# A change to a kernel

A Trainium2 kernel in raw Bass. Each change is traced through the code before it is run; then its result is given, and at the end why.

## The inputs

From the reference program:

~~~python
kernel_name = 'mk_xattn_ffn_d2_seqx_r8_2a8dde'
~~~

The reference program's inputs, by name, type and shape:

~~~text
x: float32 [2, 512, 128]
ctx_1024: float32 [2, 154, 128]
mask_BxS2_bk0: bool [2, 154]
L0_xattn_Wq: float32 [128, 128]
L0_xattn_bq: float32 [128]
L0_xattn_Wk: float32 [128, 128]
L0_xattn_bk: float32 [128]
L0_xattn_Wv: float32 [128, 128]
L0_xattn_bv: float32 [128]
L0_xattn_Wo: float32 [128, 128]
L0_xattn_bo: float32 [128]
L0_xattn_gamma: float32 [128]
L0_xattn_beta: float32 [128]
L0_ffn_wf: float32 [128, 128]
L0_ffn_uf: float32 [128, 128]
L0_ffn_bf: float32 [128]
L0_ffn_wi: float32 [128, 128]
L0_ffn_ui: float32 [128, 128]
L0_ffn_bi: float32 [128]
L0_ffn_wc: float32 [128, 128]
L0_ffn_uc: float32 [128, 128]
L0_ffn_bc: float32 [128]
L0_ffn_wo: float32 [128, 128]
L0_ffn_uo: float32 [128, 128]
L0_ffn_bo: float32 [128]
L0_ffn_in_c: float32 [128]
L1_xattn_Wq: float32 [128, 128]
L1_xattn_bq: float32 [128]
L1_xattn_Wkv: float32 [128, 256]
L1_xattn_bkv: float32 [256]
L1_xattn_Wo: float32 [128, 128]
L1_xattn_bo: float32 [128]
L1_ffn_Wg: float32 [128, 8]
L1_ffn_bg: float32 [8]
L1_ffn_W1: float32 [8, 128, 256]
L1_ffn_b1: float32 [8, 256]
L1_ffn_W2: float32 [8, 256, 128]
L1_ffn_b2: float32 [8, 128]
~~~

## The kernel

This version passes the check below. Parts that the changes do not touch are left out, as marked.

~~~python
from contextlib import ExitStack
import concourse.bass as bass
from concourse import mybir
P = 128
NB = 2
NJ = 4
T = NJ * P
TK = 154
KB = 32
TKP = P + KB
KR = TK - P
H = 16
HD = P // H
# ... lines 14 to 20 stand in the diff
BP = 64
EPS_LN = 1e-5
EPS_DEN = 1e-6
MASKED = -3e38
QK_SCALE = float(HD) ** -0.5
SLOTS = ((0, 0), (0, 1), (1, 0), (1, 1), (0, 2), (2, 0))
ROW_MASK = len(SLOTS) * HD
ROW_MAX = ROW_MASK + 1
ROWS_SCORE = ROW_MASK + 1
# ... lines 30 to 37 left out
AX = mybir.AxisListType
# ... lines 39 to 43 left out
R_BK0, R_BV0, R_BV1 = R_BG + E, R_BG + E + P, R_BG + E + 2 * P
N_ROWS = R_BV1 + P
# ... lines 46 to 57 stand in the diff
            return ctx.enter_context(nc.sbuf_tensor(name, shape, dt))
        bank = [ctx.enter_context(nc.psum_tensor(f"bank{i}", [P, 512], F32)) for i in range(8)]
        def sem(name):
            return ctx.enter_context(nc.semaphore(name))
# ... lines 62 to 64 left out
        mask_u = sb("mask_u", [1, NB, TKP], U8)
        mask_b = sb("mask_b", [1, NB, TKP], BF16)
# ... lines 67 to 71 left out
        row = sb("row", [P, N_ROWS])
# ... lines 73 to 81 left out
        pick_e = sb("pick_e", [3 * E, E, P], BF16)
        ident = sb("ident", [P, P])
# ... lines 84 to 92 left out
        gate1 = sb("gate1", [P, 3])
# ... lines 94 to 99 stand in the diff
        rstd = sb("rstd", [P, N_LN, NB, NJ])
        neg_mean = sb("neg_mean", [P, N_LN, NB, NJ])
        mean_rstd = sb("mean_rstd", [P, N_LN, NB, NJ])
        k0 = sb("k0", [P, NB, 2, P])
        k0_b = sb("k0_b", [P, NB, 2, P])
        k0_m = sb("k0_m", [P, NB, 2, P])
        k0_e = sb("k0_e", [P, NB, 2, P])
# ... lines 107 to 111 left out
        a_f = sb("a_f", [P, NB, T])
        q_m = sb("q_m", [P, NB, T])
        q_e = sb("q_e", [P, NB, T])
# ... lines 115 to 117 left out
        r_t = sb("r_t", [P, NB, NJ, P])
# ... lines 119 to 121 left out
        g_act = sb("g_act", [P, NB, 3, T])
# ... lines 123 to 125 left out
        cell = y_t[:].rearrange("p b j d -> p b (j d)")
# ... lines 127 to 130 left out
        s_n = a_n
# ... lines 132 to 154 stand in the diff
        e_n = z_n
        e_f = z_f
        e_h = sb("e_h", [P, NB, T], F32R)
# ... lines 158 to 169 left out
        hit2w = sb("hit2w", [P, NB, NJ, E])
# ... lines 171 to 183 stand in the diff
        ld_ctx = sem("ld_ctx")
        ld_row = sem("ld_row")
        ld_col = sem("ld_col")
        ld_mask = sem("ld_mask")
# ... lines 188 to 206 left out
        mask_ready = sem("mask_ready")
# ... lines 208 to 223 left out
        k_stacked = [sem(f"k_stacked{b}") for b in range(NB)]
# ... lines 225 to 256 left out
        q_stacked = [sem(f"q_stacked{b}") for b in range(NB)]
        score_mm = sem("score_mm")
        max_taken = sem("max_taken")
        nm_parts = sem("nm_parts")
        nm_tr = sem("nm_tr")
        nm_f_ready = sem("nm_f_ready")
# ... lines 263 to 270 stand in the diff
        o_f_ready = sem("o_f_ready")
# ... lines 272 to 285 left out
        comb_tr = sem("comb_tr")
        comb_f_ready = sem("comb_f_ready")
        comb_b_mm = sem("comb_b_mm")
        comb_b_ready = sem("comb_b_ready")
# ... lines 290 to 295 left out
        y_mm = sem("y_mm")
        y_f_ready = sem("y_f_ready")
        y_tr = sem("y_tr")
        res_ready = sem("res_ready")
# ... lines 300 to 316 stand in the diff
            for b in range(NB):
                sp.dma_start(x_t[:, b], x[b].rearrange("(p j) d -> p j d", j=NJ)).then_inc(ld_x[b], 16)
            sp.dma_start(row[:], rows.partition_broadcast(P)).then_inc(ld_row, 16)
# ... lines 320 to 325 left out
            sp.wait_ge(mask_ready, 1)
# ... lines 327 to 357 left out
        def _(pool):
            steps = [0]
            def link(ins):
                steps[0] += 1
                ins.then_inc(pool_step, 1)
                pool.wait_ge(pool_step, steps[0])
# ... lines 364 to 370 left out
            def rstd_of(n, b):
                k = n * NB + b
                pool.wait_ge(var_ready, k + 1)
                link(pool.tensor_tensor(rstd[:, n, b], vare[:, n, b], m_half[:], ALU.pow))
                pool.tensor_tensor(mean_rstd[:, n, b], neg_mean[:, n, b], rstd[:, n, b], ALU.mult)\
                    .then_inc(rstd_ready, 1)
            def weight_lo(k):
                pool.wait_ge(w_hi, k + 1)
                w, h, lo = (w1_s, w1_h, w1_l) if k < 4 else (w2_s, w2_h, w2_l)
# ... lines 380 to 394 left out
            pool.tensor_tensor(k_part[:, :, 2], k_r1[:], k_part[:, :, 1], ALU.subtract).then_inc(k_parts, 1)
            for b in range(NB):
                rstd_of(LN_R, b)
            for b in range(NB):
                rstd_of(LN_X1, b)
# ... lines 400 to 417 stand in the diff
            pool.wait_ge(w_lo, 4)
# ... lines 419 to 432 left out
            pool.tensor_tensor(b2_part[:, 2], b2_r[:], b2_part[:, 1], ALU.subtract).then_inc(b2_ready, 1)
            for k in range(4, 8):
                weight_lo(k)
            def hidden_lo(b, e):
                for c in range(HC):
# ... lines 438 to 441 left out
                    if g >= NH:
# ... lines 443 to 449 stand in the diff
                hidden_lo(0, e)
# ... lines 451 to 453 left out
        def _(act):
            act.dma_start(ctx_t[:, :, 0:TK], ctxt).then_inc(ld_ctx, 16)
            act.dma_start(wc_s[:], w_ctx).then_inc(ld_ctx, 16)
            act.dma_start(col[:], cols).then_inc(ld_col, 16)
            act.dma_start(mask_u[:, :, 0:TK], mask).then_inc(ld_mask, 16)
            def copy_out(src, dst, ready, n, done):
                act.wait_ge(ready, n)
                nc.scalar.activation(dst, src, ACT.Copy).then_inc(done, 1)
# ... lines 462 to 512 left out
            nc.scalar.activation(uo_half[:], wf_s[:, 7 * P:8 * P], ACT.Copy, scale=0.5).then_inc(uo_ready, 1)
# ... lines 514 to 516 left out
            for b in range(NB):
# ... lines 518 to 523 stand in the diff
                    if step == 0 and g == 2:
                        copy_out(bank[7][:], z_f[:, 1], z_tr, 2, z_f_ready)
# ... lines 526 to 537 left out
            def max_out(b, k):
# ... lines 539 to 558 stand in the diff
                    nc.scalar.activation(e_f[:, b], first, ACT.Copy).then_inc(e_f_ready, 1)
                elif piece == T_GATE:
# ... lines 561 to 574 stand in the diff
                    g = n * HC + c
                    act.wait_ge(h1_mm, g + 1)
                    if g >= NH:
                        act.wait_ge(y_mm, (g - NH) // HC + 1)
                        n_pool, n_dve = lo_counts(g - NH + 1)
                        act.wait_ge(hid_lo_pool, n_pool)
                        if n_dve:
                            act.wait_ge(hid_lo_dve, n_dve)
                    v = e * HC + c
                    nc.scalar.activation(hid[:, g % NH], bank[RING[g % 4]][:], ACT.Relu,
                                         bias=col[:, C_B1 + v:C_B1 + v + 1], scale=1.0).then_inc(hid_full, 1)
            def hidden_hi(n):
# ... lines 587 to 615 stand in the diff
                for j in range(NJ):
                    last = pe.transpose(dst[:, j * P:(j + 1) * P], src[:, j], ident[:])
# ... lines 618 to 640 left out
            def numerator(b):
# ... lines 642 to 647 left out
                for j in range(NJ):
                    o = bank[4 + b][:, j * P:(j + 1) * P]
                    pe.matmul(o, a_f[:, b, j * P:(j + 1) * P], ident[:], start=j == 0, stop=False,
                              skip_group_check=True)
# ... lines 652 to 697 left out
            for b in range(NB):
                pe.matmul(bank[b][:], uo_half[:], cell[:, 1], start=False, stop=True).then_inc(h_mm, 1)
# ... lines 700 to 706 left out
            for b in range(NB):
                pe.wait_ge(s_ready, b + 1)
                pe.wait_ge(s_ready_act, b + 1)
# ... lines 710 to 746 stand in the diff
                if i < HG:
                    last = pe.matmul(o[:], k_stack[BP * b:BP * b + ROWS_ALL, hq * HG + i, 0:P],
                                     q_stack[BP * b:BP * b + ROWS_ALL, hq * HG + i], start=True, stop=True)
                else:
                    for g in range(HG):
# ... lines 752 to 787 stand in the diff
                    pe.wait_ge(o_f_ready, b + 1)
                    for j in range(NJ):
                        last = pe.matmul(second[:, j * P:(j + 1) * P], o_f[:, b, j * P:(j + 1) * P],
                                         w3_s[:, P:2 * P], start=True, stop=True)
                    last.then_inc(att1_mm, 1)
                elif piece == T_IN:
                    pe.wait_ge(e_ready, b + 1)
                    transposes(first, e_n[:, b], e_tr)
                elif piece == T_GATE:
                    pe.wait_ge(e_f_ready, b + 1)
                    for j in range(NJ):
                        last = pe.matmul(second[:, j * E:(j + 1) * E], e_f[:, b, j * P:(j + 1) * P],
                                         w3_s[:, 2 * P:2 * P + E], start=True, stop=True)
                    last.then_inc(logit_mm, 1)
                elif piece == T_COMB:
                    pe.wait_ge(comb_ready, b + 1)
                    pe.wait_ge(e_l_ready, b + 1)
                    comb_ps = first[0:3 * E, 0:T // 2].bitcast(BF16)
                    for j in range(NJ):
                        last = pe.transpose(comb_ps[:, j * P:(j + 1) * P], comb_part[:, b, j], ident_b[:])
                    last.then_inc(comb_tr, 1)
            def comb_spread(n):
                b, e = divmod(n, E)
                if e == 0:
# ... lines 812 to 818 stand in the diff
                if e == 0:
                    pe.wait_ge(e_l_ready, b + 1)
# ... lines 821 to 827 stand in the diff
                    wh, wl = w1_h[:, e, c * P:(c + 1) * P], w1_l[:, e, c * P:(c + 1) * P]
                    pe.matmul(o, wh, e_h[:, b], start=True, stop=False)
                    pe.matmul(o, wh, e_l[:, b], start=False, stop=False)
# ... lines 831 to 837 stand in the diff
                        pe.matmul(y, b2_part[:, k], comb_f[:, b], start=k == 0, stop=False)
                for c in range(HC):
                    g = n * HC + c
                    pe.wait_ge(hid_hi[c], n + 1)
                    n_pool, n_dve = lo_counts(g + 1)
                    pe.wait_ge(hid_lo_pool, n_pool)
                    if n_dve:
                        pe.wait_ge(hid_lo_dve, n_dve)
# ... lines 846 to 849 left out
                last.then_inc(y_mm, 1)
# ... lines 851 to 893 stand in the diff
                    comb_spread(n + 1)
# ... lines 895 to 898 left out
        def _(dve):
            steps = [0]
            def link(ins):
                steps[0] += 1
                ins.then_inc(dve_step, 1)
                dve.wait_ge(dve_step, steps[0])
            def ln_stats(n, b, src):
# ... lines 906 to 912 left out
                dve.tensor_scalar(vare[:, n, b], mv[:, n, b, :, 1], EPS_LN, None, ALU.add).then_inc(var_ready, 1)
# ... lines 914 to 920 left out
            def by_tile(ap):
                return ap.rearrange("p (j d) -> p j d", j=NJ)
            dve.memset(ctx_t[:, :, TK:TKP], 0.0).then_inc(pad_ready, 1)
            dve.memset(eps_den[:], EPS_DEN).then_inc(eps_ready, 1)
# ... lines 925 to 931 stand in the diff
            for g in range(HG):
                last = dve.tensor_copy(ctx_rep[:, :, g], ctx_t[:, :, P:TKP])
# ... lines 934 to 936 left out
# ... lines 937 to 949 stand in the diff
                dve.tensor_tensor(k0_b[:, b, 0], bank[b][:, 0:P], row[:, R_BK0:R_BK0 + P], ALU.add)
# ... lines 951 to 954 left out
                dve.tensor_tensor(v0[:, b, 1, 0:P], bank[2 + b][:, P:2 * P], row[:, R_BV0:R_BV0 + P],
                                  ALU.add).then_inc(v0_ready, 1)
            def keys_phi(b):
                dve.wait_ge(k0_exp, b + 1)
                dve.scalar_tensor_tensor(out=k0[:, b], in0=k0_b[:, b], scalar=1.0, in1=k0_e[:, b],
                                         op0=ALU.add, op1=ALU.max).then_inc(k0_ready, 1)
# ... lines 961 to 967 left out
            def reciprocal(b):
                dve.wait_ge(den_ready, b + 1)
                dve.reciprocal(rden[:, b], den[:, b]).then_inc(rden_ready, 1)
# ... lines 971 to 994 left out
            dve.tensor_scalar(c0_half[:], col[:, C_INC:C_INC + 1], 0.5, None, ALU.mult).then_inc(gate_c_ready, 1)
# ... lines 996 to 1004 stand in the diff
                                                scalar=mv[:, LN_R, 0, j, 0:1], in1=gamma[:, j],
                                                op0=ALU.subtract, op1=ALU.mult)
# ... lines 1007 to 1035 left out
            for b in range(NB):
                dve.wait_ge(h_tr, b + 1)
                dve.tensor_tensor(x2[:, b], by_tile(bank[6 + b][:]), x1[:, b], ALU.add).then_inc(x2_ready, 1)
# ... lines 1039 to 1042 left out
            for b in range(NB):
# ... lines 1044 to 1046 left out
                dve.tensor_copy(q_part[:, b, 0], q1[:, b]).then_inc(q_parts, 1)
                dve.wait_ge(q_parts, 3 * b + 1)
                link(dve.tensor_tensor(q_r1[:, b], q1[:, b], q_part[:, b, 0], ALU.subtract))
# ... lines 1050 to 1090 stand in the diff
                    dve.tensor_tensor(x3[:, b], by_tile(second[:]), x2_bo[:, b], ALU.add).then_inc(x3_ready, 1)
                    dve.wait_ge(x3_ready, b + 1)
                    ln_stats(LN_X3, b, x3[:, b])
                elif piece == T_IN:
                    ln_apply(LN_X3, b, x3, e_n).then_inc(e_ready, 1)
# ... lines 1096 to 1131 left out
            def hidden(n):
                for c in range(HC):
# ... lines 1134 to 1136 left out
                    dve.wait_ge(comb_b_ready, n + 1)
                    dve.tensor_tensor(h, h, comb_b[:, n % NCB], ALU.mult).then_inc(weighted, 1)
                    if c == 0:
                        dve.wait_ge(weighted, g + 1)
                        dve.tensor_copy(hid_h[:, g % NH], h).then_inc(hid_hi[0], 1)
            def hidden_lo(n):
                if not lo_on_pool(n % E, 1):
                    g = n * HC + 1
                    dve.wait_ge(hid_hi[1], n + 1)
                    dve.tensor_tensor(hid_l[:, g % NH], hid[:, g % NH], hid_h[:, g % NH].bitcast(F32),
# ... lines 1147 to 1165 stand in the diff
def kernel(**inputs):
# ... lines 1167 to 1193 left out
    for name, v in laid.items():
        v = np.ascontiguousarray(v)
        arrays[f"in_{name}"] = v
        args.append(nc.dram_tensor(f"in_{name}", v.shape, mybir.dt.from_np(v.dtype), kind="ExternalInput").ap())
    args.append(nc.dram_tensor("out_x", (NB, T, P), F32, kind="ExternalOutput").ap())
# ... lines 1199 to 1201 left out
~~~

## The check

Each version is built for the chip and then run in the instruction-level simulator with its race detector on. The run must end, and the outputs must be finite and agree with the reference within bounds. A version can fail by a data race, a semaphore race, a deadlock, NaN or inf, wrong values, a read of memory that it has not written, or a refusal by the build. The simulator fills memory that was never written with NaN and refuses most reads of bytes that still belong to an earlier tile. The race detector takes semaphore waits and drains, with what follows from them, as order. Queue order serves between TensorE's matmuls and transposes, except in the row-tile case below; on another engine it does not order a compute instruction's write after an earlier compute instruction's read, whatever the distance. It also counts as data races, when nothing orders them, two engines on one PSUM bank and 32-partition quadrant, reads included; two matmuls from different row tiles of one tiling mode into one bank and quadrant; and two Pool instructions in which different Q7 cores both read or both write the same 16 partitions, the cores being counted from each operand's start partition. A wait on an engine's compute instruction covers its earlier compute instructions. Most reads of SBUF or PSUM bytes last written under another tensor's name are refused, padding included.

## Change 1, to the kernel above

~~~diff
--- before.py
+++ after.py
@@ -14,7 +14,6 @@
 HG = 4
 HQ = H // HG
 GW = 32
-HQA = GW // (HD + 1)
 HALVES = ((0, 9), (9, 7))
 E = 8
 HC = 2
@@ -46,12 +45,15 @@
 LN_X, LN_R, LN_X1, LN_X2, LN_X3 = range(5)
 N_LN = 5
 NJ_DVE = 2
-T_OUT, T_NORM, T_PROJ, T_IN, T_GATE, T_COMB = range(6)
-TAIL_UNITS = (3, 6, 9, 13, 16)
-TAIL_PE = {0: T_OUT, 1: T_NORM, 2: T_PROJ, 4: T_IN, 5: T_GATE, 7: T_COMB}
-TAIL_ACT = {1: T_PROJ, 4: T_IN, 5: T_GATE, 7: T_COMB}
-TAIL_DVE = {0: T_NORM, 2: T_PROJ, 3: T_IN, 5: T_GATE}
-TAIL_LN = 3
+T_NORM0, T_NORM1, T_NORM2, T_NORM3, T_TURN, T_PROJ, T_IN, T_GATE, T_COMB = range(9)
+TAIL_UNITS = {6: T_NORM0, 7: T_NORM1, 8: T_NORM2, 9: T_NORM3, 11: T_TURN, 13: T_PROJ, 16: T_IN, 18: T_GATE}
+TAIL_PE = {0: (T_NORM0, T_NORM1), 1: (T_NORM2, T_NORM3), 2: (T_TURN,), 3: (T_PROJ,), 5: (T_IN,), 6: (T_GATE,),
+           7: (T_COMB,)}
+TAIL_ACT = {2: (T_PROJ,), 5: (T_IN,), 6: (T_GATE,), 7: (T_COMB,)}
+TAIL_DVE = {0: (T_NORM0, T_NORM1), 1: (T_NORM2, T_NORM3), 3: (T_PROJ,), 4: (T_IN,), 6: (T_GATE,)}
+TAIL_LN = 4
+LN_X3_UNIT = 13
+LAG = 4
 def two_blocks(nc, x, ctxt, mask, w_ctx, w_l0, w_ffn, w_l1, cols, rows, w1, w2, b2, out):
     with ExitStack() as ctx:
         def sb(name, shape, dt=F32):
@@ -94,6 +96,7 @@
         c0_half = sb("c0_half", [P, 1])
         eps_den = sb("eps_den", [P, 1])
         v_done = sb("v_done", [1, 1])
+        o_done = sb("o_done", [1, 1])
         stats = sb("stats", [P, N_LN, NB, NJ, 6])
         mv = sb("mv", [P, N_LN, NB, NJ, 2])
         vare = sb("vare", [P, N_LN, NB, NJ])
@@ -132,23 +135,28 @@
         s_f = a_f
         q1 = q_m
         q_r1 = q_e
-        q_part = sb("q_part", [P, NB, 3, T], BF16)
+        hid_h = sb("hid_h", [P, NB * 3, T], F32R)
+        hid_l = sb("hid_l", [P, NB * 3, T], F32R)
+        q_part = g_act[:, 0].bitcast(BF16).rearrange("p s (b t) -> p b s t", b=NB)
         q_stack = sb("q_stack", [P, H, T], BF16)
-        k1 = sb("k1", [P, NB, TKP])
-        k_r1 = sb("k_r1", [P, NB, TKP])
-        k_part = sb("k_part", [P, NB, 3, TKP], BF16)
+        k1 = g_act[:, 0, 1, 0:NB * TKP].rearrange("p (b k) -> p b k", b=NB)
+        k_r1 = g_act[:, 0, 2, 0:NB * TKP].rearrange("p (b k) -> p b k", b=NB)
+        k_part = g_act[:, 1, 1].bitcast(BF16)[:, 0:NB * 3 * TKP].rearrange("p (b s k) -> p b s k", b=NB, s=3)
         k_stack = sb("k_stack", [P, H, TKP], BF16)
         v1 = k0_m
-        v_a = sb("v_a", [P, NB, H, GW])
-        v_b = sb("v_b", [P, NB, HQ, HG * GW])
+        v1f = k0_e
+        v_a = sb("v_a", [P, NB, HQ, HG, HG * GW], F32R)
+        v_b = sb("v_b", [P, NB, HQ, HG * GW], F32R)
         nmax = sb("nmax", [P, NB, NJ, H])
         nm_r1 = sb("nm_r1", [P, NB, NJ, H])
         nm_part = [sb(f"nm_part{k}", [P, NB, NJ, 3, n], BF16) for k, (_, n) in enumerate(HALVES)]
         nm_f = [sb(f"nm_f{k}", [3 * n, T], BF16) for k, (_, n) in enumerate(HALVES)]
-        o_ev = (q_m, q_e)
         NPR = NB * 3
         prob = g_act[:].rearrange("p s g t -> p (s g) t")
-        rsum = sb("rsum", [P, NB, NJ, H])
+        prob_h, prob_l = hid_h, hid_l
+        o_ev = ((q_m[:, 0], q_m[:, 1], q_e[:, 0], q_e[:, 1]), (a_f[:, 0], a_f[:, 1], cell[:, 0], cell[:, 1]))
+        o_sum = r_t[:].rearrange("p b j d -> p b (j d)").rearrange("p b (q n d) -> p b q n d", q=HQ, d=HD)
+        rsum = sb("rsum", [P, NB, HQ, NJ * HG])
         o_t = z_n
         o_f = z_f
         x3 = r_t
@@ -171,13 +179,11 @@
         comb = sb("comb", [P, NB, NJ, E])
         comb_r = sb("comb_r", [P, NB, NJ, E])
         comb_part = sb("comb_part", [P, NB, NJ, 3, E], BF16)
-        comb_f = sb("comb_f", [3 * E, NB, T], BF16)
+        comb_f = k0[0:3 * E].rearrange("p b c d -> p (b c d)").bitcast(BF16).rearrange("p (b t) -> p b t", b=NB)
         NCB = 3
         comb_b = w1_s[:].rearrange("p e h -> p (e h)")[:, 0:NCB * T].rearrange("p (n t) -> p n t", t=T)
         NH = NPR
         hid = prob
-        hid_h = sb("hid_h", [P, NH, T], F32R)
-        hid_l = sb("hid_l", [P, NH, T], F32R)
         y_f = q_m
         res = x1
         ld_x = [sem(f"ld_x{b}") for b in range(NB)]
@@ -263,8 +269,14 @@
         nm_stacked = [[sem(f"nm_stacked{b}_{k}") for k in range(2)] for b in range(NB)]
         st_mm = sem("st_mm")
         prob_ready = sem("prob_ready")
+        prob_hi_act = sem("prob_hi_act")
+        prob_hi_dve = sem("prob_hi_dve")
+        prob_lo_pool = sem("prob_lo_pool")
+        prob_lo_dve = sem("prob_lo_dve")
         pv_mm = sem("pv_mm")
         o_ev_ready = sem("o_ev_ready")
+        o_normed = sem("o_normed")
+        o_summed = sem("o_summed")
         o_turned = sem("o_turned")
         o_ready = sem("o_ready")
         o_tr = sem("o_tr")
@@ -300,17 +312,50 @@
         stored = sem("stored")
         UPB = H + HQ
         UNITS = [(hq, i) for hq in range(HQ) for i in range(HG + 1)]
+        UNITS_ALL = NB * UPB
         RING = (0, 1, 6, 7)
-        PAIR = ((4, 5), (2, 3))
-        MAX_GROUPS = [[(g, min(3, h0 + n - g)) for g in range(h0, h0 + n, 3)] for h0, n in HALVES]
-        NG = NJ * sum(len(m) for m in MAX_GROUPS)
-        def head_col(hq):
-            return (HD + 1) * (hq % HQA)
+        PV = (4, 5)
+        TB = (2, 3)
+        XP = ((4, 5), (2, 3))
+        GROUPS = [(b, k, j, g, min(3, h0 + n - g)) for b in range(NB) for k, (h0, n) in enumerate(HALVES)
+                  for j in range(NJ) for g in range(h0, h0 + n, 3)]
+        END = [[sum(v[:2] <= (b, k) for v in GROUPS) for k in range(2)] for b in range(NB)]
+        ITEMS = []
+        for n in range(END[0][0], len(GROUPS)):
+            ITEMS.append(n)
+            for b in range(NB):
+                for k in range(2):
+                    if n + 1 == END[b][k] + 2:
+                        ITEMS.append((b, k))
+        ITEMS.append((1, 1))
+        ALONE = 7
+        PER_UNIT = {u: 2 if u % 3 == 2 else 1 for u in range(UNITS_ALL)}
+        def items_after(u):
+            lo = ALONE + sum(PER_UNIT[v] for v in range(u)) if u >= 0 else 0
+            return range(lo, min(len(ITEMS), lo + (PER_UNIT[u] if u >= 0 else ALONE)))
+        def bank_of(n):
+            return RING[n % 4] if n < END[0][0] else TB[ITEMS.index(n) % 2]
+        def hi_on_act(u):
+            b, n = divmod(u, UPB)
+            return n % 5 != 4 if b == 0 else n % 2 == 0
+        def p_lo_on_pool(u):
+            b, n = divmod(u, UPB)
+            return n % 5 != 3 if b == 0 else n % 5 not in (1, 3)
+        def hi_counts(n):
+            at = [hi_on_act(u) for u in range(n)]
+            return sum(at), n - sum(at)
+        def p_lo_counts(n):
+            at = [p_lo_on_pool(u) for u in range(n)]
+            return sum(at), n - sum(at)
         def lo_on_pool(e, c):
             return c == 0 or e % 2 == 0
         def lo_counts(n):
             at = [lo_on_pool(v // HC % E, v % HC) for v in range(n)]
             return sum(at), n - sum(at)
+        def wait_both(engine, sem_a, sem_b, counts):
+            for s_, n in zip((sem_a, sem_b), counts):
+                if n:
+                    engine.wait_ge(s_, n)
         block = ctx.enter_context(nc.Block())
         @block.sync
         def _(sp):
@@ -400,18 +445,20 @@
             pool.wait_ge(v_pad, 1)
             for b in range(NB):
                 pool.wait_ge(v1_ready, b + 1)
-                for hq in range(HQ):
-                    c0 = head_col(hq)
-                    s = slice(hq * HG * HD, (hq + 1) * HG * HD)
-                    link(pool.tensor_tensor(v_a[:, b, hq * HG:(hq + 1) * HG, c0:c0 + HD],
-                                            v1[:, b, 0, s].rearrange("p (g d) -> p g d", d=HD),
-                                            row[:, R_BV1 + s.start:R_BV1 + s.stop].rearrange("p (g d) -> p g d", d=HD),
-                                            ALU.add))
-                    for g in range(HG):
-                        q = slice(KB * g, KB * g + KB)
-                        f = slice((hq * HG + g) * HD, (hq * HG + g + 1) * HD)
-                        link(pool.tensor_tensor(v_b[q, b, hq, GW * g + c0:GW * g + c0 + HD], v1[q, b, 1, f],
-                                                row[q, R_BV1 + f.start:R_BV1 + f.stop], ALU.add))
+                bv = row[:, R_BV1:R_BV1 + P].rearrange("p (o d) -> p o d", o=1).broadcast_to([P, 2, P])
+                link(pool.tensor_tensor(v1f[:, b], v1[:, b], bv, ALU.add))
+                for g in range(HG):
+                    whole = v1f[:, b, 0].rearrange("p (q g d) -> p q g d", g=HG, d=HD)[:, :, g]
+                    hi = v_a[:, b, :, g, GW * g:GW * g + HD]
+                    link(pool.tensor_copy(hi, whole))
+                    link(pool.tensor_tensor(v_a[:, b, :, g, GW * g + HD + 1:GW * g + 2 * HD + 1], whole,
+                                            hi.bitcast(F32), ALU.subtract))
+                    q = slice(KB * g, KB * g + KB)
+                    whole = v1f[q, b, 1].rearrange("p (q g d) -> p q g d", g=HG, d=HD)[:, :, g]
+                    hi = v_b[q, b, :, GW * g:GW * g + HD]
+                    link(pool.tensor_copy(hi, whole))
+                    link(pool.tensor_tensor(v_b[q, b, :, GW * g + HD + 1:GW * g + 2 * HD + 1], whole,
+                                            hi.bitcast(F32), ALU.subtract))
             pool.memset(v_done[:], 0.0).then_inc(v_ready, 1)
             for k in range(0, 4):
                 weight_lo(k)
@@ -443,7 +490,20 @@
                         pool.wait_ge(y_mm, (g - NH) // HC + 1)
                     pool.tensor_tensor(hid_l[:, g % NH], hid[:, g % NH], hid_h[:, g % NH].bitcast(F32),
                                        ALU.subtract).then_inc(hid_lo_pool, 1)
-            rstd_of(LN_X3, 0)
+            for u in range(UNITS_ALL):
+                if u == UPB + LN_X3_UNIT:
+                    rstd_of(LN_X3, 0)
+                if not p_lo_on_pool(u):
+                    continue
+                n_act, n_dve = hi_counts(u + 1)
+                if hi_on_act(u):
+                    pool.wait_ge(prob_hi_act, n_act)
+                else:
+                    pool.wait_ge(prob_hi_dve, n_dve)
+                if u >= NPR:
+                    pool.wait_ge(pv_mm, u - NPR + 1)
+                pool.tensor_tensor(prob_l[:, u % NPR], prob[:, u % NPR], prob_h[:, u % NPR].bitcast(F32),
+                                   ALU.subtract).then_inc(prob_lo_pool, 1)
             for e in range(E):
                 if e == TAIL_LN:
                     rstd_of(LN_X3, 1)
@@ -518,6 +578,8 @@
                 normalise(LN_X1, b, lambda b, j: x1[:, b, j], z_n, z_ready_act)
                 if b == 0:
                     copy_out(bank[6][:], z_f[:, 0], z_tr, 1, z_f_ready)
+            for b in range(NB):
+                act.wait_ge(k_stacked[b], 16 * (len(SLOTS) + 2))
             for step in range(NB):
                 bias = gate0 if step == 0 else gate1
                 for g in range(3):
@@ -539,20 +601,26 @@
                 n = 3 * HALVES[k][1]
                 if b == 1:
                     act.wait_ge(nm_stacked[0][k], 16)
-                copy_out(bank[2 + k][0:n, 0:T // 2].bitcast(BF16), nm_f[k][:], nm_tr, 2 * b + k + 1, nm_f_ready)
-            def exps(b, n):
-                u = b * UPB + n
+                src = bank[TB[ITEMS.index((b, k)) % 2]]
+                copy_out(src[0:n, 0:T // 2].bitcast(BF16), nm_f[k][:], nm_tr, 2 * b + k + 1, nm_f_ready)
+            def exps(u):
                 act.wait_ge(st_mm, u + 1)
                 if u >= NPR:
-                    act.wait_ge(pv_mm, u - NPR + 1)
+                    wait_both(act, prob_lo_pool, prob_lo_dve, p_lo_counts(u - NPR + 1))
                 nc.scalar.activation(prob[:, u % NPR], bank[RING[u % 4]][:], ACT.Exp).then_inc(prob_ready, 1)
+            def prob_hi(u):
+                if hi_on_act(u):
+                    act.wait_ge(prob_ready, u + 1)
+                    if u >= NPR:
+                        act.wait_ge(pv_mm, u - NPR + 1)
+                    nc.scalar.activation(prob_h[:, u % NPR], prob[:, u % NPR], ACT.Copy).then_inc(prob_hi_act, 1)
+            def group_out(m):
+                b, hq = divmod(m, HQ)
+                act.wait_ge(pv_mm, b * UPB + (hq + 1) * (HG + 1))
+                nc.scalar.activation(o_ev[b][hq], bank[PV[m % 2]][:], ACT.Copy).then_inc(o_ev_ready, 1)
             def tail(b, piece):
-                first, second = (bank[i][:] for i in PAIR[b])
-                if piece == T_OUT:
-                    act.wait_ge(pv_mm, (b + 1) * UPB)
-                    nc.scalar.activation(o_ev[0][:, b], first, ACT.Copy)
-                    nc.scalar.activation(o_ev[1][:, b], second, ACT.Copy).then_inc(o_ev_ready, 1)
-                elif piece == T_PROJ:
+                first = bank[TB[0]][:]
+                if piece == T_PROJ:
                     copy_out(first, o_f[:, b], o_tr, b + 1, o_f_ready)
                 elif piece == T_IN:
                     copy_out(first, e_h[:, b], e_tr, b + 1, e_h_ready)
@@ -561,14 +629,14 @@
                     act.wait_ge(gap_ready, b + 1)
                     nc.scalar.activation(gap_e[:, b], gap[:, b], ACT.Exp).then_inc(gap_exp, 1)
                 elif piece == T_COMB:
-                    copy_out(bank[PAIR[b][0]][0:3 * E, 0:T // 2].bitcast(BF16), comb_f[:, b], comb_tr, b + 1,
+                    copy_out(bank[TB[0]][0:3 * E, 0:T // 2].bitcast(BF16), comb_f[:, b], comb_tr, b + 1,
                              comb_f_ready)
             def spread_comb(n):
                 b = n // E
                 act.wait_ge(comb_b_mm, n + 1)
                 if n >= NCB:
                     act.wait_ge(weighted, (n - NCB + 1) * HC)
-                nc.scalar.activation(comb_b[:, n % NCB], bank[PAIR[b][1]][:], ACT.Copy).then_inc(comb_b_ready, 1)
+                nc.scalar.activation(comb_b[:, n % NCB], bank[XP[b][1]][:], ACT.Copy).then_inc(comb_b_ready, 1)
             def hidden(n):
                 b, e = divmod(n, E)
                 for c in range(HC):
@@ -587,29 +655,33 @@
                 g = n * HC + 1
                 act.wait_ge(weighted, g + 1)
                 nc.scalar.activation(hid_h[:, g % NH], hid[:, g % NH], ACT.Copy).then_inc(hid_hi[1], 1)
-            for k in range(2):
-                max_out(0, k)
-            for n in range(UPB):
-                exps(0, n)
-            for k in range(2):
-                max_out(1, k)
-            for n in range(UPB):
-                if n in TAIL_UNITS:
-                    tail(0, TAIL_UNITS.index(n))
-                exps(1, n)
+            act.wait_ge(q_stacked[1], 16 * (len(SLOTS) + 1))
+            for u in range(-1, UNITS_ALL + LAG + 1):
+                if 0 <= u < UNITS_ALL:
+                    exps(u)
+                if 0 <= u - 1 < UNITS_ALL:
+                    prob_hi(u - 1)
+                if u < UNITS_ALL:
+                    for i in items_after(u):
+                        if isinstance(ITEMS[i], tuple):
+                            max_out(*ITEMS[i])
+                m, late = divmod(u - LAG - 1, HG + 1)
+                if late == HG and m >= 0:
+                    group_out(m)
+                if u - UPB in TAIL_UNITS:
+                    tail(0, TAIL_UNITS[u - UPB])
             tail(0, T_COMB)
-            tail(1, T_OUT)
             for n in range(NB * E + 1):
                 if n < NB * E:
                     spread_comb(n)
                     hidden(n)
-                    if n in TAIL_ACT:
-                        tail(1, TAIL_ACT[n])
                 if n >= 1:
                     hidden_hi(n - 1)
-                if n >= 1 and n % E == 2 and n > E:
-                    copy_out(bank[PAIR[0][0]][:], y_f[:, 0], y_mm, E, y_f_ready)
-            copy_out(bank[PAIR[1][0]][:], y_f[:, 1], y_mm, NB * E, y_f_ready)
+                for k in TAIL_ACT.get(n, ()):
+                    tail(1, k)
+                if n == E + 2:
+                    copy_out(bank[XP[0][0]][:], y_f[:, 0], y_mm, E, y_f_ready)
+            copy_out(bank[XP[1][0]][:], y_f[:, 1], y_mm, NB * E, y_f_ready)
         @block.tensor
         def _(pe):
             def transposes(dst, src, done):
@@ -710,37 +782,42 @@
                 transposes(bank[2 + b], s_n[:, b], s_tr)
                 pe.wait_ge(s_f_ready, b + 1)
                 pe.matmul(bank[4 + b][:], w3_s[:, 0:P], s_f[:, b], start=True, stop=True).then_inc(q1_mm, 1)
-            def scores(b, ring):
-                n = b * NG
-                for k, groups in enumerate(MAX_GROUPS):
-                    for j in range(NJ):
-                        for h0, nh in groups:
-                            m = n - b * NG
-                            if m >= len(ring):
-                                pe.wait_ge(max_taken, n - len(ring) + 1)
-                            for i in range(nh):
-                                last = pe.matmul(bank[ring[m % len(ring)]][:, i * TK:(i + 1) * TK],
-                                                 q_stack[BP * b:BP * b + ROWS_SCORE, h0 + i, j * P:(j + 1) * P],
-                                                 k_stack[BP * b:BP * b + ROWS_SCORE, h0 + i, 0:TK],
-                                                 start=True, stop=True)
-                            last.then_inc(score_mm, 1)
-                            n += 1
-                            yield None
+            def scores(n):
+                b, _, j, h0, nh = GROUPS[n]
+                for i in range(nh):
+                    last = pe.matmul(bank[bank_of(n)][:, i * TK:(i + 1) * TK],
+                                     q_stack[BP * b:BP * b + ROWS_SCORE, h0 + i, j * P:(j + 1) * P],
+                                     k_stack[BP * b:BP * b + ROWS_SCORE, h0 + i, 0:TK], start=True, stop=True)
+                last.then_inc(score_mm, 1)
             def max_turn(b, k):
                 pe.wait_ge(nm_parts, 2 * b + k + 1)
-                h0, n = HALVES[k]
-                nm_ps = bank[2 + k][0:3 * n, 0:T // 2].bitcast(BF16)
+                nm_ps = bank[TB[ITEMS.index((b, k)) % 2]][0:3 * HALVES[k][1], 0:T // 2].bitcast(BF16)
                 for j in range(NJ):
                     last = pe.transpose(nm_ps[:, j * P:(j + 1) * P], nm_part[k][:, b, j], ident_b[:])
                 last.then_inc(nm_tr, 1)
-            def st(b, n):
-                u = b * UPB + n
+            def item(i):
+                if i >= 2:
+                    before = ITEMS[i - 2]
+                    if isinstance(before, tuple):
+                        pe.wait_ge(nm_f_ready, 2 * before[0] + before[1] + 1)
+                    else:
+                        pe.wait_ge(max_taken, before + 1)
+                it = ITEMS[i]
+                if isinstance(it, tuple):
+                    max_turn(*it)
+                else:
+                    if it == END[0][1]:
+                        pe.wait_ge(q_stacked[1], 16 * (len(SLOTS) + 1))
+                        pe.wait_ge(k_stacked[1], 16 * (len(SLOTS) + 2))
+                    scores(it)
+            def st(u):
+                b, n = divmod(u, UPB)
                 hq, i = UNITS[n]
                 pe.wait_ge(nm_stacked[b][0], 16)
-                if min(hq * HG + i, H - 1) >= HALVES[1][0] or hq * HG + HG > HALVES[1][0]:
+                if hq * HG + (i if i < HG else HG - 1) >= HALVES[1][0]:
                     pe.wait_ge(nm_stacked[b][1], 16)
                 if u < 4:
-                    pe.wait_ge(max_taken, NG)
+                    pe.wait_ge(max_taken, END[0][0])
                 else:
                     pe.wait_ge(prob_ready, u - 3)
                 o = bank[RING[u % 4]]
@@ -752,36 +829,37 @@
                         last = pe.matmul(o[KB * g:KB * g + KB], k_stack[BP * b:BP * b + ROWS_ALL, hq * HG + g, P:TKP],
                                          q_stack[BP * b:BP * b + ROWS_ALL, hq * HG + g], start=True, stop=True)
                 last.then_inc(st_mm, 1)
-            def pv(b, n):
-                u = b * UPB + n
+            def pv(u):
+                b, n = divmod(u, UPB)
                 hq, i = UNITS[n]
-                o = bank[PAIR[b][hq // HQA]]
-                pe.wait_ge(prob_ready, u + 1)
-                if n == 0 and b == 0:
+                m = b * HQ + hq
+                o = bank[PV[m % 2]]
+                if u == 0:
                     pe.wait_ge(v_ready, 1)
                     pe.wait_ge(q_parts, 3 * NB)
-                if i < HG:
-                    last = pe.matmul(o[GW * i:GW * i + GW], v_a[:, b, hq * HG + i], prob[:, u % NPR],
-                                     start=hq % HQA == 0, stop=False, skip_group_check=True)
-                else:
-                    last = pe.matmul(o[:], v_b[:, b, hq], prob[:, u % NPR], start=False,
-                                     stop=hq % HQA == HQA - 1 or hq == HQ - 1, skip_group_check=True)
+                if i == 0 and m >= 2:
+                    pe.wait_ge(o_ev_ready, m - 1)
+                wait_both(pe, prob_hi_act, prob_hi_dve, hi_counts(u + 1))
+                wait_both(pe, prob_lo_pool, prob_lo_dve, p_lo_counts(u + 1))
+                for part in (prob_h, prob_l):
+                    last = pe.matmul(o[:], v_a[:, b, hq, i] if i < HG else v_b[:, b, hq], part[:, u % NPR],
+                                     start=i == 0 and part is prob_h, stop=i == HG and part is prob_l)
                 last.then_inc(pv_mm, 1)
-            LAG = 3
-            def attend(b, n):
-                if n < UPB:
-                    st(b, n)
-                if n >= LAG:
-                    pv(b, n - LAG)
             def tail(b, piece):
-                first, second = (bank[i] for i in PAIR[b])
-                if piece == T_OUT:
-                    pe.wait_ge(o_ev_ready, b + 1)
-                    for k, dst in enumerate((first, second)):
-                        for j in range(NJ):
-                            last = pe.transpose(dst[:, j * P:(j + 1) * P], o_ev[k][:, b, j * P:(j + 1) * P], ident[:])
+                first, second = (bank[i] for i in TB)
+                if piece <= T_NORM3:
+                    hq = piece - T_NORM0
+                    pe.wait_ge(o_ev_ready, b * HQ + hq + 1)
+                    if b == 0 and hq == 0:
+                        pe.wait_ge(max_taken, len(GROUPS))
+                        pe.wait_ge(nm_f_ready, 2 * NB)
+                    if hq >= 2:
+                        pe.wait_ge(o_summed, b * HQ + hq - 1)
+                    for j in range(NJ):
+                        last = pe.transpose(bank[TB[hq % 2]][:, j * P:(j + 1) * P],
+                                            o_ev[b][hq][:, j * P:(j + 1) * P], ident[:])
                     last.then_inc(o_turned, 1)
-                elif piece == T_NORM:
+                elif piece == T_TURN:
                     pe.wait_ge(o_ready, b + 1)
                     transposes(first, o_t[:, b], o_tr)
                 elif piece == T_PROJ:
@@ -812,7 +890,7 @@
                     pe.wait_ge(comb_f_ready, b + 1)
                 else:
                     pe.wait_ge(comb_b_ready, n)
-                pe.matmul(bank[PAIR[b][1]][:], pick_e[:, e], comb_f[:, b], start=True, stop=True)\
+                pe.matmul(bank[XP[b][1]][:], pick_e[:, e], comb_f[:, b], start=True, stop=True)\
                   .then_inc(comb_b_mm, 1)
             def up(n):
                 b, e = divmod(n, E)
@@ -821,7 +899,7 @@
                 for c in range(HC):
                     g = n * HC + c
                     if g == 0:
-                        pe.wait_ge(prob_ready, NB * UPB)
+                        pe.wait_ge(prob_ready, UNITS_ALL)
                     if g >= 4:
                         pe.wait_ge(hid_full, g - 3)
                     o = bank[RING[g % 4]][:]
@@ -831,7 +909,7 @@
                     pe.matmul(o, wl, e_h[:, b], start=False, stop=True).then_inc(h1_mm, 1)
             def down(n):
                 b, e = divmod(n, E)
-                y = bank[PAIR[b][0]][:]
+                y = bank[XP[b][0]][:]
                 if e == 0:
                     pe.wait_ge(b2_ready, 1)
                     for k in range(3):
@@ -851,43 +929,33 @@
             def y_turn(b):
                 pe.wait_ge(y_f_ready, b + 1)
                 for j in range(NJ):
-                    last = pe.transpose(bank[PAIR[b][1]][:, j * P:(j + 1) * P], y_f[:, b, j * P:(j + 1) * P], ident[:])
+                    last = pe.transpose(bank[XP[b][1]][:, j * P:(j + 1) * P], y_f[:, b, j * P:(j + 1) * P], ident[:])
                 last.then_inc(y_tr, 1)
             pe.wait_ge(q_stacked[0], 16 * (len(SLOTS) + 1))
             pe.wait_ge(k_stacked[0], 16 * (len(SLOTS) + 2))
             pe.wait_ge(x2_ready, NB)
-            half = NJ * len(MAX_GROUPS[0])
-            for m, _ in enumerate(scores(0, RING)):
-                if m == half + 3:
-                    max_turn(0, 0)
-            max_turn(0, 1)
-            pe.wait_ge(nm_f_ready, 2)
-            pe.wait_ge(q_stacked[1], 16 * (len(SLOTS) + 1))
-            pe.wait_ge(k_stacked[1], 16 * (len(SLOTS) + 2))
-            other = scores(1, PAIR[1])
-            for n in range(UPB + LAG):
-                attend(0, n)
-                next(other, None)
-                if n % 5 == 4:
-                    next(other, None)
-            for _ in other:
-                pass
-            pe.wait_ge(max_taken, 2 * NG)
-            max_turn(1, 0)
-            max_turn(1, 1)
-            pe.wait_ge(nm_f_ready, 4)
-            for n in range(UPB + LAG):
-                attend(1, n)
-                if n in TAIL_UNITS:
-                    tail(0, TAIL_UNITS.index(n))
+            for n in range(END[0][0]):
+                if n >= 4:
+                    pe.wait_ge(max_taken, n - 3)
+                scores(n)
+            for u in range(-1, UNITS_ALL + LAG):
+                if 0 <= u < UNITS_ALL:
+                    st(u)
+                if u >= LAG:
+                    pv(u - LAG)
+                if u < UNITS_ALL:
+                    for i in items_after(u):
+                        item(i)
+                if u - UPB in TAIL_UNITS:
+                    tail(0, TAIL_UNITS[u - UPB])
             tail(0, T_COMB)
             pe.wait_ge(w_lo, 8)
             comb_spread(0)
             for n in range(NB * E + 2):
                 if n < NB * E:
                     up(n)
-                if n in TAIL_PE:
-                    tail(1, TAIL_PE[n])
+                for k in TAIL_PE.get(n, ()):
+                    tail(1, k)
                 if n >= 2:
                     down(n - 2)
                 if n + 1 < NB * E:
@@ -925,7 +993,7 @@
             dve.memset(v0[:, :, :, P:P + 1], 1.0)
             dve.memset(ones_b[:], 1.0)
             link(dve.memset(mask_b[:], MASKED))
-            link(dve.memset(v_a[:], 0.0))
+            link(dve.memset(v_a[:].bitcast(F32), 0.0))
             dve.wait_ge(ld_x[0], 16)
             ln_stats(LN_X, 0, x_t[:, 0])
             dve.wait_ge(ld_ctx, 32)
@@ -937,13 +1005,14 @@
             dve.wait_ge(ld_col, 16)
             dve.tensor_scalar(bq0_1[:], col[:, C_BQ0:C_BQ0 + 1], 1.0, None, ALU.add)
             dve.tensor_scalar(bq0_neg[:], col[:, C_BQ0:C_BQ0 + 1], -1.0, None, ALU.mult).then_inc(bq0_ready, 1)
-            link(dve.memset(v_b[:], 0.0))
-            for hq in range(HQ):
-                c = head_col(hq) + HD
-                dve.memset(v_a[:, :, hq * HG:(hq + 1) * HG, c:c + 1], 1.0)
-                for g in range(HG):
-                    last = dve.memset(v_b[KB * g:KB * g + KB, :, hq, GW * g + c:GW * g + c + 1], 1.0)
+            link(dve.memset(v_b[:].bitcast(F32), 0.0))
+            for g in range(HG):
+                dve.memset(v_a[:, :, :, g, GW * g + HD:GW * g + HD + 1].bitcast(F32), 1.0)
+                last = dve.memset(v_b[KB * g:KB * g + KB, :, :, GW * g + HD:GW * g + HD + 1].bitcast(F32), 1.0)
             last.then_inc(v_pad, 1)
+            dve.wait_ge(ld_mask, 16)
+            dve.tensor_scalar(mask_b[:, :, 0:TK], mask_u[:, :, 0:TK], MASKED, None, ALU.mult)\
+               .then_inc(mask_ready, 1)
             dve.wait_ge(ld_row, 16)
             def keys_values(b):
                 dve.wait_ge(ctx_a_mm, b + 1)
@@ -996,9 +1065,6 @@
             for b in range(NB):
                 dve.wait_ge(att0_mm, b + 1)
                 ln_stats(LN_R, b, by_tile(bank[4 + b][:]))
-            dve.wait_ge(ld_mask, 16)
-            dve.tensor_scalar(mask_b[:, :, 0:TK], mask_u[:, :, 0:TK], MASKED, None, ALU.mult)\
-               .then_inc(mask_ready, 1)
             gamma = row[:, R_GAMMA:R_GAMMA + P].rearrange("p (o d) -> p o d", o=1).broadcast_to([P, NJ, P])
             for j in range(NJ):
                 last = dve.scalar_tensor_tensor(out=r_t[:, 0, j], in0=bank[4][:, j * P:(j + 1) * P],
@@ -1050,41 +1116,56 @@
                 dve.tensor_copy(q_part[:, b, 1], q_r1[:, b]).then_inc(q_parts, 1)
                 dve.wait_ge(q_parts, 3 * b + 2)
                 dve.tensor_tensor(q_part[:, b, 2], q_r1[:, b], q_part[:, b, 1], ALU.subtract).then_inc(q_parts, 1)
-            def maxima(b, ring):
-                n = b * NG
-                for k, groups in enumerate(MAX_GROUPS):
-                    for j in range(NJ):
-                        for h0, nh in groups:
-                            dve.wait_ge(score_mm, n + 1)
-                            src = bank[ring[(n - b * NG) % len(ring)]][:, 0:nh * TK]
-                            dve.tensor_reduce(nmax[:, b, j, h0:h0 + nh], src.rearrange("p (h k) -> p h k", k=TK),
-                                              AX.X, ALU.max, negate=True).then_inc(max_taken, 1)
-                            n += 1
+            def maximum(n):
+                b, k, j, h0, nh = GROUPS[n]
+                dve.wait_ge(score_mm, n + 1)
+                src = bank[bank_of(n)][:, 0:nh * TK]
+                dve.tensor_reduce(nmax[:, b, j, h0:h0 + nh], src.rearrange("p (h k) -> p h k", k=TK),
+                                  AX.X, ALU.max, negate=True).then_inc(max_taken, 1)
+                if n + 1 == END[b][k]:
                     h0, nh = HALVES[k]
                     whole, rest, part = nmax[:, b, :, h0:h0 + nh], nm_r1[:, b, :, h0:h0 + nh], nm_part[k][:, b]
-                    dve.wait_ge(max_taken, n)
+                    dve.wait_ge(max_taken, n + 1)
                     link(dve.tensor_copy(part[:, :, 0], whole))
                     link(dve.tensor_tensor(rest, whole, part[:, :, 0], ALU.subtract))
                     link(dve.tensor_copy(part[:, :, 1], rest))
                     dve.tensor_tensor(part[:, :, 2], rest, part[:, :, 1], ALU.subtract).then_inc(nm_parts, 1)
+            def prob_hi(u):
+                if not hi_on_act(u):
+                    dve.wait_ge(prob_ready, u + 1)
+                    if u >= NPR:
+                        dve.wait_ge(pv_mm, u - NPR + 1)
+                    dve.tensor_copy(prob_h[:, u % NPR], prob[:, u % NPR]).then_inc(prob_hi_dve, 1)
+            def prob_lo(u):
+                if not p_lo_on_pool(u):
+                    n_act, n_dve = hi_counts(u + 1)
+                    if hi_on_act(u):
+                        dve.wait_ge(prob_hi_act, n_act)
+                    else:
+                        dve.wait_ge(prob_hi_dve, n_dve)
+                    if u >= NPR:
+                        dve.wait_ge(pv_mm, u - NPR + 1)
+                    dve.tensor_tensor(prob_l[:, u % NPR], prob[:, u % NPR], prob_h[:, u % NPR].bitcast(F32),
+                                      ALU.subtract).then_inc(prob_lo_dve, 1)
             def tail(b, piece):
-                first, second = (bank[i] for i in PAIR[b])
-                if piece == T_NORM:
-                    dve.wait_ge(o_turned, b + 1)
-                    view = [t[:].rearrange("p (j g c) -> p j g c", j=NJ, g=HG) for t in (first, second)]
-                    for hq in range(HQ):
-                        c = head_col(hq) + HD
-                        last = dve.reciprocal(rsum[:, b, :, hq * HG:(hq + 1) * HG], view[hq // HQA][:, :, :, c])
-                    link(last)
-                    for j in range(NJ):
-                        for hq in range(HQ):
-                            c0 = head_col(hq)
-                            dst = o_t[:, b, j, hq * HG * HD:(hq + 1) * HG * HD].rearrange("p (g d) -> p g d", d=HD)
-                            last = dve.tensor_tensor(dst, view[hq // HQA][:, j, :, c0:c0 + HD],
-                                                     rsum[:, b, j, hq * HG:(hq + 1) * HG]
-                                                     .rearrange("p (g o) -> p g o", o=1)
-                                                     .broadcast_to([P, HG, HD]), ALU.mult)
-                    last.then_inc(o_ready, 1)
+                first, second = (bank[i] for i in TB)
+                if piece <= T_NORM3:
+                    hq = piece - T_NORM0
+                    dve.wait_ge(o_turned, b * HQ + hq + 1)
+                    view = bank[TB[hq % 2]][:].rearrange("p (n c) -> p n c", c=GW)
+                    dve.tensor_copy(o_sum[:, b, hq], view[:, :, HD + 1:2 * HD + 1])
+                    link(dve.reciprocal(rsum[:, b, hq], view[:, :, HD]))
+                    dve.tensor_tensor(o_sum[:, b, hq], view[:, :, 0:HD], o_sum[:, b, hq], ALU.add)\
+                       .then_inc(o_summed, 1)
+                    dve.wait_ge(o_summed, b * HQ + hq + 1)
+                    f = slice(hq * HG * HD, (hq + 1) * HG * HD)
+                    dve.tensor_tensor(o_t[:, b, :, f].rearrange("p j (g d) -> p j g d", d=HD),
+                                      o_sum[:, b, hq].rearrange("p (j g) d -> p j g d", j=NJ),
+                                      rsum[:, b, hq].rearrange("p (j g o) -> p j g o", j=NJ, o=1)
+                                      .broadcast_to([P, NJ, HG, HD]), ALU.mult).then_inc(o_normed, 1)
+                    if piece == T_NORM3:
+                        dve.wait_ge(o_normed, (b + 1) * HQ)
+                        dve.memset(o_done[:], 0.0).then_inc(o_ready, 1)
                 elif piece == T_PROJ:
                     dve.wait_ge(att1_mm, b + 1)
                     dve.wait_ge(x2_bo_ready, b + 1)
@@ -1147,19 +1228,28 @@
                                       ALU.subtract).then_inc(hid_lo_dve, 1)
             def finish(b):
                 dve.wait_ge(y_tr, b + 1)
-                dve.tensor_tensor(res[:, b], by_tile(bank[PAIR[b][1]][:]), x3[:, b], ALU.add).then_inc(res_ready, 1)
+                dve.tensor_tensor(res[:, b], by_tile(bank[XP[b][1]][:]), x3[:, b], ALU.add).then_inc(res_ready, 1)
             dve.tensor_copy(iota_f[:], iota_u[:])
-            maxima(0, RING)
-            maxima(1, PAIR[1])
-            for k in range(T_COMB):
-                tail(0, k)
+            for n in range(END[0][0]):
+                maximum(n)
+            for u in range(-1, UNITS_ALL + 1):
+                if 0 <= u < UNITS_ALL:
+                    prob_hi(u)
+                if u >= 1:
+                    prob_lo(u - 1)
+                if u < UNITS_ALL:
+                    for i in items_after(u):
+                        if not isinstance(ITEMS[i], tuple):
+                            maximum(ITEMS[i])
+                if u - UPB in TAIL_UNITS:
+                    tail(0, TAIL_UNITS[u - UPB])
             for n in range(NB * E + 1):
                 if n < NB * E:
                     hidden(n)
                 if n >= 1:
                     hidden_lo(n - 1)
-                if n in TAIL_DVE:
-                    tail(1, TAIL_DVE[n])
+                for k in TAIL_DVE.get(n, ()):
+                    tail(1, k)
                 if n == E + 3:
                     finish(0)
             finish(1)
~~~

### Trace

1. The diff, in its order.
 - Constants: `HQA` goes. The tail pieces become nine, with `TAIL_UNITS` a dict of units, `LAG = 4`, `LN_X3_UNIT = 13`, `TAIL_LN = 4`.
 - Buffers: `o_done` is new. `q_part`, `k1`, `k_r1`, `k_part` become views of `g_act`, `comb_f` a view of `k0`, `v1f = k0_e`. `v_a` grows to [P,2,4,4,128] F32R. `prob_h`/`prob_l` are `hid_h`/`hid_l`. `o_ev` is in `q_m`, `q_e`, `a_f`, `cell`, and `o_sum` in `r_t`.
 - Semaphores: `prob_hi_*`, `prob_lo_*`, `o_normed`, `o_summed`.
 - Banks: ring 0,1,6,7; `PV` 4,5; `TB` 2,3; `XP` for the FFN.
 - Pool: new value split and a probability low-part loop.
 - ACT: waits on `k_stacked` and `q_stacked[1]`, high parts, `group_out`.
 - PE: `item`, new `st`, `pv` and norm turns.
 - DVE: `mask_ready` moves earlier; `maximum`, `prob_hi`, `prob_lo`, four norm pieces.

2. Space. `v_a` goes from 4096 to 16384 bytes per partition, +12288. Removed are `q_part` 6144, `k1` and `k_r1` 2560, `k_part` 1920, `comb_f` 2048: 12672. `rsum` stays 512 bytes. The total does not grow, beyond the tiny `o_done` with its alignment.

3. View shapes. `g_act[:, 0]` as BF16 is [P,3,1024], split into two b of 512. `k1` takes 320 of 512 floats. `k_part` takes 960 of 1024 halves. `comb_f` takes 24 partitions of 512 floats, 1024 halves. All fit, and names stay those of the owners, so no read crosses a tensor name.

4. Do the gates overwrite `k_part` before its DMA? ACT waits for both `k_stacked[b]` at 16*8 before the first gate. Does that wait hang? The mask DMA needs `mask_ready`, which formerly came after `att0_mm`. It now needs only `ld_mask`, issued early by ACT. Pool makes `k_parts` before `rstd_of(LN_R, ...)`, ahead of the gates. The SP order at 327 to 357 is left out; nothing printed places a q copy ahead of a k copy.

5. Does `exps` overwrite `q_part`? ACT waits `q_stacked[1]`. `q_stacked[0]` is awaited by PE before `st`, and `exps` waits `st_mm`. Closed.

6. Values. `v1f` overwrites `k0_e`, which DVE reads in `keys_phi`. Pool has by then passed `rstd_of(LN_X1, b)`, whose `var_ready` comes from later DVE instructions. Each Pool write is a `link`, so shifted core ranges are ordered too. Columns for head g: high at 32g..32g+7, one at 32g+8, low at 32g+9..32g+16; the rest is zero from the linked memsets. `v_pad` covers the ones. The F32R bytes holding 0.0 and 1.0 are exact. The Trainium skill does not say whether a memset through a F32 view is refused.

7. Groups. `END` is [[12,24],[36,48]]. `ITEMS` has 40 entries: (0,0) at 2, (0,1) at 15, (1,0) at 28, (1,1) at 39. Seven run at u=-1, then 1,1,2 per unit; 33 more end at u=24. `st(11)` needs (0,1), issued at u=6. `st(20)` needs (1,0), issued at u=16. `st(31)` is the first of b=1 to need (1,1), issued at u=24. Each need is met earlier in PE order.

8. Banks 2 and 3 during items. `item(i)` waits for the reader of item i-2: `max_taken` or `nm_f_ready`. That also orders the change from row tile 0 to 64. Items 0 and 1 follow the s transposes, whose ACT copies PE awaited by `s_f_ready`. T_NORM0 of b=0 waits `max_taken` 48 and `nm_f_ready` 4.

9. Attention loop, u=10. PE `st(10)` waits `prob_ready` 7. `pv(6)` needs high and low of 6: ACT iteration 7 or DVE iteration 6, and Pool or DVE iteration 7. ACT `exps(10)` waits low parts through 4. `prob_hi(9)` waits `pv_mm` 4, done in PE iteration 7. DVE `prob_lo(9)` needs ACT's iteration 10 high part, which waits only on older work. No cycle. In u=-1 the chain `maximum(11)`, `nm_parts` 1, `max_turn`, `nm_f_ready` 1, item 4 also closes.

10. Slot reuse. `prob` slot u%6 is rewritten after low part u-6, which followed high part u-6. `prob_h` and `prob_l` are rewritten after `pv_mm` u-5, and `pv` waited for both parts. Last: u=39 is high on DVE (n=19 odd) and low on Pool (19%5=4); the counts match. `hidden(0)` follows `group_out(7)`, which waited `pv_mm` 40, so every old reader of the shared slots is finished.

11. PV banks. Group m ends at `pv(5m+4)`, in PE iteration 5m+8, and `group_out(m)` runs at ACT iteration 5m+9. Group m+2 first waits `o_ev_ready` m+1. Start and stop occur once per group, with full 128-row operands. `group_out(7)` is at u=44, the final ACT iteration; `comb_spread(0)` into bank 5 waits `comb_f_ready`, a later ACT instruction. `down(0)` into bank 4 comes after too.

12. Normalising. A turned bank holds (j g) 16 blocks of 32. `rsum` [P,16] and `o_sum` [P,16,8] index alike. `link` on the reciprocal covers the preceding copy, and `o_summed` orders the last multiply. The add has only one PSUM input. Bank reuse for hq 2 and 3 waits `o_summed` of hq-2. `x3`, in the same bytes, follows `o_ready`, after `o_normed` 4(b+1).

13. Tail of b=0: turn at 31, projection at 33, Pool `rstd_of` before unit 33, T_IN at 36, gate at 38. Pool blocks on DVE iteration 33, whose needs are low parts up to 32. DVE takes low 32 itself (n=12, 12%5=2 is Pool's: corrected in step 14).

14. Low 32 belongs to Pool, which does it before the `rstd_of` at 33; DVE has none there. PE iteration 33 needs low 29, also earlier. `exps(33)` needs low 27. Closed.

15. Tail of b=1. PE n=1 T_NORM2 waits `o_summed` 5, from DVE n=0. PE n=2 T_TURN waits DVE n=1, which uses hidden 2 and 3 only. DVE n=3 projection feeds Pool's e=4 `rstd_of`; ACT `hidden(4)` needs low 0 to 2 and 3 by then. T_IN DVE 4, PE/ACT 5; gate 6 on all; comb 7. `comb_spread(8)` into bank 3 waits `comb_f_ready` 2. Pool's earlier `weight_lo` calls need `w_hi` 8, and the printed ACT and DVE code from attention onward issues none, so those lie before it.

16. `o_ev[1]` in `a_f` and `cell`: the printed readers, the numerator, q1 and h matmuls, are over. Other aliases of these in left-out lines cannot be judged.

17. Weighing. No fault was found. The riskiest new access is `exps` and the gates writing `g_act` over the parts DMAs read, closed by `act.wait_ge(k_stacked[b], ...)` and `act.wait_ge(q_stacked[1], ...)`. Remaining doubt lies in hidden aliases, SP order and build rules for F32R memsets. The forecast is a pass.

Verdict before the run: it passes the check (chance of passing: 75 in 100).

### Result

The version passed the check.

## Why change 1 passed

A near version failed with a data race:

~~~text
PsumBankConflict: PSUM bank conflict (core 0): Activation READ(bank3) and the earlier PE WRITE(bank3) both use PSUM bank 3, partitions 0-31, and nothing orders them: the earlier instruction is PE instruction #324 and engine Activation is only synchronized with PE instructions through #313.
Prior Instruction I-1597 :  PE Matmult out=[dt.float32@bank3_set+384:[[512, 128], [1, 128]]] in=[dt.float32@ident_set:[[128, 128], [1, 128]], dt.float32@q_m_set+896:[[1024, 128], [1, 128]]] start_tensor_calc=True stop_tensor_calc=True is_transpose=True tile_size=(128, 128) tile_position=(0, 0)  update:S[o_turned]++1
[cut]
~~~

From that version to this one:

~~~diff
--- before.py
+++ after.py
@@ -47,5 +47,5 @@
 NJ_DVE = 2
 T_NORM0, T_NORM1, T_NORM2, T_NORM3, T_TURN, T_PROJ, T_IN, T_GATE, T_COMB = range(9)
-TAIL_UNITS = {4: T_NORM0, 5: T_NORM1, 6: T_NORM2, 7: T_NORM3, 9: T_TURN, 11: T_PROJ, 14: T_IN, 17: T_GATE}
+TAIL_UNITS = {6: T_NORM0, 7: T_NORM1, 8: T_NORM2, 9: T_NORM3, 11: T_TURN, 13: T_PROJ, 16: T_IN, 18: T_GATE}
 TAIL_PE = {0: (T_NORM0, T_NORM1), 1: (T_NORM2, T_NORM3), 2: (T_TURN,), 3: (T_PROJ,), 5: (T_IN,), 6: (T_GATE,),
            7: (T_COMB,)}
@@ -676,8 +676,8 @@
                     spread_comb(n)
                     hidden(n)
-                    for k in TAIL_ACT.get(n, ()):
-                        tail(1, k)
                 if n >= 1:
                     hidden_hi(n - 1)
+                for k in TAIL_ACT.get(n, ()):
+                    tail(1, k)
                 if n == E + 2:
                     copy_out(bank[XP[0][0]][:], y_f[:, 0], y_mm, E, y_f_ready)
@@ -851,4 +851,7 @@
                     hq = piece - T_NORM0
                     pe.wait_ge(o_ev_ready, b * HQ + hq + 1)
+                    if b == 0 and hq == 0:
+                        pe.wait_ge(max_taken, len(GROUPS))
+                        pe.wait_ge(nm_f_ready, 2 * NB)
                     if hq >= 2:
                         pe.wait_ge(o_summed, b * HQ + hq - 1)
~~~

The place most easily broken is bank 3 where the score work of block 1 ends and the normalising tail of block 0 begins. `ITEMS` has 40 entries. Its last, (1, 1), is index 39, so `max_turn(1, 1)` turns into bank 3 after unit 24, and ACT's `max_out(1, 1)` copies it out. T_NORM1 then transposes `o_ev[0][1]` into the same bank.

The line that keeps this right is `pe.wait_ge(nm_f_ready, 2 * NB)`. It stands before T_NORM0 and so, in PE order, before T_NORM1 too. `pe.wait_ge(max_taken, len(GROUPS))` names the last maximum, read from bank 2, which the `nm_parts` wait in `max_turn(1, 1)` already covers.

The near version lacked both waits and ran T_NORM1 at unit 25. Its message names a PE transpose from `q_m_set+896`, which is `q_m[:, 1]`, j = 3, hence T_NORM1 of block 0. The ACT read is likely `max_out(1, 1)`.

Moving the pieces to units 26 and 27 would not order the pair by itself (not run). At unit 27 PE has waited for `prob_ready` 24 and for the high parts through 23. High part 23 is DVE's (n = 3 is odd), and the last ACT work among them, `exps(23)` and high part 22, is issued before that copy. The rule, that two engines on one bank and quadrant need an order, comes from the message and the check; the Trainium skill's PSUM page reports such collisions as hardware errors.

The trace in hindsight. The forecast was right. Step 8 decided it: it quotes `max_taken` 48 and `nm_f_ready` 4 before T_NORM0, though it does not say that the second guards T_NORM1's bank 3, and step 17 ranks another access as riskiest.
Step 4 is false in "It now needs only `ld_mask`": the DVE queue also waits `ld_x[0]`, `ld_ctx` and `ld_col` first.
Step 9 is false in "DVE `prob_lo(9)` needs ACT's iteration 10 high part": 9 % 5 = 4, so DVE makes high part 9 in iteration 9, and Pool makes low part 9.
Step 13's owner of low 32 was corrected in step 14.
Steps 4, 6, 15 and 16 rested partly on left-out lines. The pass settles, for the simulator and build, the SP order, hidden aliases and F32 memsets.

To carry over. When tail work is interleaved into banks that an earlier pipeline still drains, find that pipeline's last item in each bank and the wait that covers its reader on the other engine; a later issue slot is not such a wait.
